# A change to a kernel

A Trainium2 kernel in raw Bass. Each change is traced through the code before it is run; then its result is given, and at the end why.

## The inputs

From the reference program:

~~~python
kernel_name = 'mk_perceiver_d1_seqx_r8_b7f3fa'
~~~

The reference program's inputs, by name, type and shape:

~~~text
x: float32 [16, 64, 128]
ctx_1024: float32 [16, 1601, 128]
L0_xattn_Wq: float32 [128, 128]
L0_xattn_bq: float32 [128]
L0_xattn_Wk: float32 [128, 128]
L0_xattn_bk: float32 [128]
L0_xattn_Wv: float32 [128, 128]
L0_xattn_bv: float32 [128]
L0_xattn_Wo: float32 [128, 128]
L0_xattn_bo: float32 [128]
L0_attn_ln1_w: float32 [128]
L0_attn_ln1_b: float32 [128]
L0_attn_ln2_w: float32 [128]
L0_attn_ln2_b: float32 [128]
L0_attn_in_proj_w: float32 [644, 128]
L0_attn_conv_w: float32 [384, 4]
L0_attn_conv_b: float32 [384]
L0_attn_dt_bias: float32 [4]
L0_attn_A_log: float32 [4]
L0_attn_D_param: float32 [4]
L0_attn_norm_w: float32 [256]
L0_attn_out_proj_w: float32 [128, 256]
L0_attn_fc_w: float32 [512, 128]
L0_attn_fc_b: float32 [512]
L0_attn_proj_w: float32 [128, 512]
L0_attn_proj_b: float32 [128]
L0_ffn_centroid: float32 [8, 128]
L0_ffn_Wg: float32 [8, 128, 342]
L0_ffn_bg: float32 [8, 342]
L0_ffn_W1: float32 [8, 128, 342]
L0_ffn_b1: float32 [8, 342]
L0_ffn_W2: float32 [8, 342, 128]
L0_ffn_b2: float32 [8, 128]
~~~

## The kernel

This version passes the check below. Parts that the changes do not touch are left out, as marked.

~~~python
from contextlib import ExitStack
import concourse.bass as bass
from concourse import mybir
ALU = mybir.AluOpType
ACT = mybir.ActivationFunctionType
AX = mybir.AxisListType
F32 = mybir.dt.float32
BF16 = mybir.dt.bfloat16
P = 128
B, LQ, LK = 16, 64, 1601
H, HD = 16, 8
T = B * LQ
NT = T // P
EPS = 1e-5
G = 4
# ... lines 16 to 21 left out
LKP = NK * P
LKS = 1632
VW, VH = GH * HD + 2, GH - 1
NPROB, NSCORE, NSLOT, NQ = 4, 3, 3, 4
PREFETCH = 3
# ... lines 27 to 33 stand in the diff
V_CW, V_CB, V_D, V_NW, V_FCB = 9, 21, 24, 26, 28
V_BQL = 32
NV = 36
R_BV, R_BO, R_PB, R_ALOG, R_DTB = 0, 128, 256, 384, 388
NR = 392
MH = 4
E, NH, HT = 8, 3, 114
# ... lines 41 to 43 left out
def units_at(i, k):
    found = []
    for b in (i + 1, i + 2):
        lead = {1: 0, 2: 3}.get(b, LEAD)
        found += [(b, u) for u in range(16) if 1 <= b < B and
                  NK * (b - 1) - lead + (lead + 8) * u // 16 == NK * i + k]
    return found
def keys_at(i, k):
    steps = K_STEPS if i else (9, 11)
    return [(i + PREFETCH, steps.index(k))] if k in steps and i + PREFETCH < B else []
def turn_step(i):
    return 9 if i else 10
def tail_at(i, k):
    at = NK * (i - B + 2) + k - TAIL
# ... lines 58 to 60 left out
TOKENS = (0, P, 512, T)
# ... lines 62 to 68 left out
def ring_order():
    order = [("k", 0, 0), ("k", 0, 1), ("x", 0, 0), ("q", 0, 0)]
    order += [("m", 0, u) for u in range(16)] + [("t", 0, 0), ("v", 2, 0), ("v", 2, 1)]
    for i in range(B):
        for k in range(NK):
            order += [("m",) + unit for unit in units_at(i, k)[:1]]
            if k in V_STEPS and 0 < i < B - 2:
# ... lines 76 to 78 left out
            if k == turn_step(i) and i + 1 < B:
# ... lines 80 to 82 left out
RING = {what: n for n, what in enumerate(ring_order())}
# ... lines 84 to 91 left out
def attention(nc, A, keep):
    with ExitStack() as ctx:
        def sb(name, shape, dt=F32):
            return ctx.enter_context(nc.sbuf_tensor(name, shape, dt))
# ... lines 96 to 210 left out
        def _(sp):
# ... lines 212 to 216 left out
            def load_later():
                for to, of in ((keep.iota, A["iota"]), (keep.wo, A["wo"]), (keep.win, A["win"]),
                               (keep.wout, A["wout"]), (keep.wfc, A["wfc"]), (keep.wproj, A["wproj"])):
                    sp.dma_start(to[:], of).then_inc(s_later, 16)
                sp.dma_start(keep.rows[:], A["rows"].to_broadcast([P, NR])).then_inc(s_later, 16)
            sp.wait_ge(s_init, 6)
            for half in HALVES:
                sp.dma_start(k_stack[half + TERM:half + TERM + 2, :, :, :], ones_in[:, :]).then_inc(s_ones, 16)
# ... lines 225 to 237 stand in the diff
                n, done = b % NSLOT, s_stack[b % NSLOT]
                if b >= NSLOT:
                    sp.wait_ge(s_score, 2 * NK * (b - NSLOT + 1))
                if b == 0:
# ... lines 242 to 244 left out
                for t in range(2):
                    if t:
                        at_step(i, H_STEP)
# ... lines 248 to 250 left out
                at_step(i, L_STEP)
# ... lines 252 to 264 left out
            def load_experts(i, k, m, r):
                if m < 2:
                    sp.wait_ge(s_split, B - 1)
                else:
                    sp.wait_ge(s_expert, 2 * (m - 1))
                at_step(i, k)
                rows = slice(32 * r, 32 * r + 32)
                sp.dma_start(ctx_in[rows, m % 2, 0:4 * NH * HT],
                             A["wgu"][rows, 2 * m:2 * m + 2].rearrange("p e g c -> p (e g c)")).then_inc(
                    s_stage[m % 2], 16)
            for i in range(-2, B):
                if i + 2 < B:
                    stack(i, i + 2)
                if i == -2:
                    load(i, 2)
                if i == -1:
                    load(i, 3)
# ... lines 282 to 288 stand in the diff
                    for r in range(4):
                        load_experts(i, 4 + r, 0, r)
                    load_experts(i, 8, 1, 0)
                if i == B - 3:
                    for r in range(4):
                        load_experts(i, 4 + r, 2, r)
# ... lines 295 to 300 stand in the diff
                if i == B - 3:
                    for r in range(1, 4):
                        load_experts(i, 9 + r, 3, r)
            sp.wait_ge(s_later, 7 * 16)
        @block.gpsimd
        def _(pool):
# ... lines 307 to 309 left out
            pool.tensor_tensor(wkv_hi[:], wkv[:], one[:].unsqueeze(2).to_broadcast([P, 2, P]),
                               ALU.mult).then_inc(s_wsplit, 1)
            pool.wait_ge(s_wsplit, 1)
            pool.tensor_tensor(wkv_lo[:], wkv[:], wkv_hi[:], ALU.subtract).then_inc(s_wsplit, 1)
            def split(b):
# ... lines 315 to 321 left out
                else:
                    made = [RING["v", b - 2, 1]] + ([RING["k", b - 2, 1]] if b > 4 else [])
                    if b == 4:
                        spare_made(pool, ("k", 2, 3))
                    pool.wait_ge(s_wide, 1 + max(made))
                pool.tensor_tensor(ctx_hi[:, n, 0:LK], ctx_in[:, n, :], one[:].to_broadcast([P, LK]),
                                   ALU.mult).then_inc(s_splithi, 1)
                pool.wait_ge(s_splithi, b)
                pool.tensor_tensor(ctx_lo[:, n, 0:LK], ctx_in[:, n, :], ctx_hi[:, n, 0:LK],
                                   ALU.subtract).then_inc(s_split, 1)
            def split_keys(b):
# ... lines 333 to 337 left out
                pool.tensor_tensor(k_hi[:, 0:LK], k_full[:, 0:LK], one[:].to_broadcast([P, LK]),
                                   ALU.mult).then_inc(s_khi, 1)
                pool.wait_ge(s_khi, b)
                pool.tensor_tensor(k_lo[:, 0:LK], k_full[:, 0:LK], k_hi[:, 0:LK], ALU.subtract).then_inc(s_klo, 1)
            def lay_queries(b):
# ... lines 343 to 348 left out
                for r in range(2):
                    pool.tensor_scalar(q_cur[:, b % NQ, :, r, :], q_terms[:, :, LQ * b:LQ * b + LQ],
                                       keep.marks[:, r:r + 1], None, ALU.mult).then_inc(s_qcur, 1)
            def low_queries(what):
                _, part, g = what
                toks = slice(TOKENS[part], TOKENS[part + 1])
                spare_emptied(pool, what)
                pool.tensor_tensor(q_terms[:, g, toks], q_full[:, g, toks], q_terms[:, g, toks],
                                   ALU.subtract).then_inc(s_qlow, 1)
# ... lines 358 to 370 left out
            for i in range(B):
                if i + 4 < B:
                    split(i + 4)
                if i + PREFETCH < B:
                    split_keys(i + PREFETCH)
                    lay_queries(i + PREFETCH)
            def split_experts(m):
                pool.wait_ge(s_stage[m % 2], 64 * (m // 2 + 1))
                got = ctx_in[:, m % 2, 0:4 * NH * HT]
                hi = keep.w_hi[:, 2 * m:2 * m + 2].rearrange("p e g c -> p (e g c)")
                lo = keep.w_lo[:, 2 * m:2 * m + 2].rearrange("p e g c -> p (e g c)")
                pool.tensor_tensor(hi, got, one[:].to_broadcast([P, 4 * NH * HT]), ALU.mult).then_inc(s_expert, 1)
                pool.wait_ge(s_expert, 2 * m + 1)
                pool.tensor_tensor(lo, got, hi, ALU.subtract).then_inc(s_expert, 1)
# ... lines 385 to 388 left out
            pool.tensor_tensor(keep.x[:], keep.x[:], keep.rows[:, R_BO:R_BO + P].unsqueeze(1).to_broadcast(
                [P, NT, P]), ALU.add).then_inc(s_xbias, 1)
            pool.tensor_tensor(keep.delta[:], keep.ident[:, 0:LQ].unsqueeze(1).to_broadcast([P, 8, LQ]),
                               keep.ident[:, LQ:P].unsqueeze(1).to_broadcast([P, 8, LQ]), ALU.add).then_inc(s_laid, 1)
            for c in range(2):
                pool.tensor_scalar(keep.skip[:, c, :], keep.ident[:], keep.vecs[:, V_D + c:V_D + c + 1], None,
                                   ALU.mult).then_inc(s_laid, 1)
            for c in range(2):
                pool.tensor_scalar(keep.wout[:, c, :], keep.wout[:, c, :], keep.vecs[:, V_NW + c:V_NW + c + 1], None,
                                   ALU.mult).then_inc(s_laid, 1)
            pool.wait_ge(s_selin, 16)
            pool.tensor_copy(keep.sel[:].rearrange("k h c -> k (h c)"), sel_in).then_inc(s_laid, 1)
# ... lines 401 to 404 left out
        def _(pe):
# ... lines 406 to 413 left out
            def turned_tokens(out, part):
                first = TOKENS[part]
# ... lines 416 to 467 left out
            def maxima(b, u):
                g, part = u // 4, u % 4
# ... lines 470 to 596 left out
        def _(act):
            for to, of in ((keep.vecs, A["vecs"]), (keep.marks, A["marks"])):
                act.dma_start(to[:], of).then_inc(s_const, 16)
# ... lines 600 to 613 left out
            def normalise(t):
                nc.scalar.activation(xn[:, t, :], keep.x[:, t, :], ACT.Identity, bias=shift_x[:, t:t + 1],
                                     scale=rstd[:, t:t + 1]).then_inc(s_xn, 1)
            def first_high():
                w = filled(act, ("q", 0, 0))
                for g in range(G):
                    last = nc.scalar.activation(q_terms[:, g, 0:P], wide[:, w, P * g:P * g + P], ACT.Identity,
                                                bias=keep.vecs[:, V_BQL + g:V_BQL + g + 1],
                                                scale=keep.marks[:, M_LOW:M_LOW + 1])
                last.then_inc(s_qhigh0, 1)
            def empty_spare(what):
# ... lines 625 to 627 left out
                if kind == "v":
                    nk = min(4, NK - 4 * j)
                    to = values[:, b % NSLOT, 4 * j:4 * j + nk, :].rearrange("p k (g c) -> p k g c", g=G)
# ... lines 631 to 638 left out
                else:
# ... lines 640 to 643 left out
                    else:
                        nc.scalar.activation(q_terms[:, j, toks], got, ACT.Identity,
                                             bias=keep.vecs[:, V_BQL + j:V_BQL + j + 1],
                                             scale=keep.marks[:, M_LOW:M_LOW + 1]).then_inc(s_qhigh0, 1)
# ... lines 648 to 656 left out
            nc.scalar.activation(rstd[:], rstd[:], ACT.Sqrt).then_inc(s_sqrt, 1)
# ... lines 658 to 690 left out
            for i in range(B):
                for k in range(NK):
                    m, step = keys_of(k), NK * i + k
                    for p in range(2):
# ... lines 695 to 697 left out
                        nc.scalar.activation(
                            probs[0:m, step % NPROB, :].rearrange("r (g p c) -> r p g c", g=G, p=2)[:, p],
                            score[0:m, (2 * step + p) % NSCORE, :].rearrange("r (g c) -> r g c", g=G), ACT.Exp,
                            scale=HD ** -0.5).then_inc(s_exp, 1)
# ... lines 702 to 707 left out
        def _(dve):
# ... lines 709 to 715 left out
            for half, there in enumerate((s_head, s_ctx[0])):
# ... lines 717 to 719 left out
                dve.tensor_tensor(ctx_lo[:, 0, ks], ctx_in[:, 0, ks], ctx_hi[:, 0, ks],
                                  ALU.subtract).then_inc(s_low0, 1)
            def first_low_keys(half):
# ... lines 723 to 725 left out
                dve.scalar_tensor_tensor(
# ... lines 727 to 729 left out
                    op0=ALU.add, op1=ALU.subtract).then_inc(s_klo0, 1)
# ... lines 731 to 742 left out
            dve.tensor_scalar(rstd[:], mean_var[:, :, 1], EPS, None, ALU.add).then_inc(s_stat, 1)
# ... lines 744 to 746 left out
            dve.scalar_tensor_tensor(out=shift_x[:], in0=mean_var[:, :, 0], scalar=-1.0, in1=rstd[:],
                                     op0=ALU.mult, op1=ALU.mult).then_inc(s_norm, 1)
# ... lines 749 to 777 left out
            def shifts(b):
# ... lines 779 to 783 left out
                dve.scalar_tensor_tensor(out=shift[:, :], in0=shift_hi[:, :],
                                         scalar=keep.marks[0:16, M_SIGN:M_SIGN + 1], in1=wide[0:16, w, 0:P],
                                         op0=ALU.mult, op1=ALU.add).then_inc(s_shift, 1)
                dve.wait_ge(s_shift, b + 1)
                dve.sem_inc(s_by_dve, 1)
            small = [0]
# ... lines 790 to 792 left out
            def settle():
                dve.wait_ge(s_small, small[0])
            def divide(p):
# ... lines 796 to 812 left out
                dve.tensor_tensor(o_tok[:, both, :], o_tok[:, both, :],
                                  keep.rows[:, R_BV:R_BV + P].unsqueeze(1).to_broadcast([P, 2, P]),
                                  ALU.add).then_inc(s_otok, 1)
# ... lines 816 to 881 left out
            dve.wait_ge(s_small, small[0])
def mamba_mlp(nc, A, keep):
    with ExitStack() as ctx:
        def sb(name, shape, dt=F32):
            return ctx.enter_context(nc.sbuf_tensor(name, shape, dt))
# ... lines 887 to 912 left out
        sel, ident_bf, delta, wout_n = keep.sel, keep.ident_bf, keep.delta, keep.wout
# ... lines 914 to 926 left out
        hid = conv
# ... lines 928 to 952 left out
        def _(sp):
            sp.dma_start(keep.w2[:], A["w2"]).then_inc(s["w"], 16)
# ... lines 955 to 959 left out
        def _(pool):
            for t in range(NT):
                pool.wait_ge(s["sq"], t // 4 + 1)
                pool.tensor_scalar(u[:, t, :], x1[:, t, :], mean_var[:, t, 0:1], rstd12[:, 0, t:t + 1],
                                   ALU.subtract, ALU.mult).then_inc(s["u"], 1)
            pool.memset(keep.ones[:], 1.0).then_inc(s["cen"], 1)
            pool.wait_ge(s["w"], 64)
            pool.tensor_tensor(keep.cent_sq[:], keep.cent[:], keep.cent[:], ALU.mult).then_inc(s["cen"], 1)
        @block.tensor
        def _(pe):
# ... lines 970 to 1016 left out
            def spread(c):
# ... lines 1018 to 1020 left out
                for t in range(2):
                    for h in range(MH):
                        at = LQ * (MH * t + h)
                        for b in range(2):
                            first = P * (2 * c + t) + LQ * b
# ... lines 1026 to 1040 left out
            def overlap(h):
                pe.wait_ge(s["silu"], 4 * h + 4)
                for t in range(4 * h, 4 * h + 4):
                    for b in range(2):
                        first = P * t + LQ * b
# ... lines 1046 to 1135 left out
            last.then_inc(s["dots"], 1)
            turn_v(2, 1, TURN_BANK[1])
        @block.scalar
        def _(act):
            def root(n, buf):
                if n > 1:
                    act.wait_ge(s["var"], n - 1)
                nc.scalar.activation(buf, buf, ACT.Sqrt).then_inc(s["sq"], 1)
            def turned(n, h, w, b):
                act.wait_ge(s["vt"], 2 * n + h + 1)
                nc.scalar.activation(vT[:, half(h)], bank(h), ACT.Identity, bias=vecs[:, b:b + 1],
                                     scale=vecs[:, w:w + 1]).then_inc(s["vtc"], 1)
            def last_tap(h, c):
                act.wait_ge(s["mm"], 3 * h + c + 1)
                nc.scalar.activation(conv[:, c, half(h)], bank(MM_BANK[h][c]), ACT.Identity,
                                     bias=vecs[:, V_CB + c:V_CB + c + 1],
                                     scale=vecs[:, V_CW + 4 * c + 3:V_CW + 4 * c + 4]).then_inc(s["tap"], 1)
# ... lines 1153 to 1179 left out
            nc.scalar.activation(decay[:], decay[:], ACT.Exp, bias=keep.marks[:, M_FIRST:M_FIRST + 1],
                                 scale=-1.0).then_inc(s["dts"], 1)
# ... lines 1182 to 1200 left out
            def rms_root(h):
                act.wait_ge(s["r"], 2 * h + 2)
                nc.scalar.activation(rms[:, 4 * h:4 * h + 4], rms[:, 4 * h:4 * h + 4], ACT.Sqrt).then_inc(s["rq"], 1)
# ... lines 1204 to 1225 left out
        def _(dve):
# ... lines 1227 to 1250 left out
            def norm_apply(src, h, n, scales):
                dve.wait_ge(s["sq"], n)
                for t in range(4 * h, 4 * h + 4):
                    dve.tensor_scalar(v[:, t, :], src[:, t, :], mean_var[:, t, 0:1], scales[:, t:t + 1],
                                      ALU.subtract, ALU.mult).then_inc(s["ln"], 1)
            dve.memset(ones[:], 1.0).then_inc(s["ones"], 1)
            def divide_last():
# ... lines 1258 to 1269 left out
                dve.tensor_tensor(o_tok[:], o_tok[:],
                                  rows[:, R_BV:R_BV + P].unsqueeze(1).to_broadcast([P, 2, P]),
                                  ALU.add).then_inc(s["o"], 1)
            def residual_last():
                dve.wait_ge(s["att"], 1)
                dve.tensor_tensor(x1[:, 6:8, :], x1[:, 6:8, :],
                                  bank(7)[:, 0:2 * P].rearrange("p (t c) -> p t c", t=2), ALU.add).then_inc(s["x1"], 1)
            def second_moments():
# ... lines 1278 to 1290 left out
                dve.tensor_tensor(both, w, a, ALU.mult).then_inc(s["var"], 1)
# ... lines 1292 to 1311 left out
            def step(ins):
                n[0] += 1
                ins.then_inc(s["dts"], 1)
                dve.wait_ge(s["dts"], n[0])
# ... lines 1316 to 1338 left out
            step(dve.tensor_tensor(decay[:], dt[:], per_head(a_exp[:, 0:MH]), ALU.mult))
# ... lines 1340 to 1343 left out
            for part in range(3):
                to = decay_parts[:, :, MH * part:MH * part + MH]
                if part < 2:
                    count(dve.tensor_copy(to, rest[:]))
                    settle()
                    dve.tensor_tensor(decay_rest[:], rest[:], to, ALU.subtract).then_inc(s["dp"], 1)
                    dve.wait_ge(s["dp"], part + 1)
                    rest = decay_rest
                else:
                    dve.tensor_copy(to, rest[:]).then_inc(s["dp"], 1)
            convolve(1, 2)
            def scan(c):
                dve.wait_ge(s["bcc"], c + 1)
                dve.tensor_tensor_scan(gain[:, c % 2, :], decay_all[:, c % 2, :],
                                       delta[:].rearrange("p c q -> p (c q)"), 0.0,
                                       ALU.mult, ALU.add).then_inc(s["scan"], 1)
            def mixed(c):
# ... lines 1361 to 1365 left out
                for t in (2 * c, 2 * c + 1):
                    dve.tensor_tensor(mix[:, t, :, :], gain[:, c % 2, 256 * (t % 2):256 * (t % 2) + 256].rearrange(
                        "p (h q) -> p h q", h=MH), cb_out(t).unsqueeze(1).to_broadcast(
                        [P, MH, LQ]), ALU.mult).then_inc(s["mix"], 1)
                for t in (2 * c, 2 * c + 1):
                    dve.wait_ge(s["xt"], t + 1)
                    dve.tensor_tensor(dtx[:, t, :].rearrange("p (h c) -> p h c", h=MH),
                                      pt[:, t % 2, 0:2 * P].rearrange("p (h c) -> p h c", h=MH),
                                      dt[:, t, :].unsqueeze(2).to_broadcast([P, MH, 64]),
                                      ALU.mult).then_inc(s["dtx"], 1)
            def gated(h):
                dve.wait_ge(s["zsil"], 2 * h + 2)
                dve.wait_ge(s["ya"], h + 1)
                for c in range(2):
# ... lines 1380 to 1382 left out
                    dve.tensor_tensor(by_batch(y), got, by_batch(zg), ALU.mult).then_inc(s["yc"], 1)
            def rms_request(h):
                tiles = slice(4 * h, 4 * h + 4)
                dve.wait_ge(s["out"], h + 1)
                dve.tensor_scalar(rms[:, tiles], bank(RMS_BANK[h])[:, tiles], 1.0 / 256, EPS,
                                  ALU.mult, ALU.add).then_inc(s["r"], 1)
                dve.wait_ge(s["r"], 2 * h + 1)
                dve.reciprocal(rms[:, tiles], rms[:, tiles]).then_inc(s["r"], 1)
            def joined(h):
                dve.wait_ge(s["rq"], h + 1)
                for t in range(4 * h, 4 * h + 4):
                    dve.scalar_tensor_tensor(out=y1[:, t, :], in0=ps[:, CB_SLOT, tok(t)], scalar=rms[:, t:t + 1],
                                             in1=u[:, t, :], op0=ALU.mult, op1=ALU.add).then_inc(s["y1"], 1)
# ... lines 1396 to 1415 left out
            one_by_one(lambda: dve.tensor_tensor(keep.x[:], x1[:], y1[:], ALU.add),
                       lambda: dve.tensor_tensor(keep.x[:], keep.x[:], rows[:, R_PB:R_PB + P].unsqueeze(
                           1).to_broadcast([P, NT, P]), ALU.add))
            for h in range(2):
                def add(t):
                    dve.wait_ge(s["pr"], t + 1)
                    one_by_one(lambda: dve.tensor_tensor(keep.x[:, t, :], keep.x[:, t, :],
                                                         bank(FC_BANK[h][t % 4])[:, 0:P], ALU.add))
                norm_request(keep.x, h, add)
                norm_apply(keep.x, h, 5 + h, rstd)
            dve.wait_ge(s["dots"], 1)
            count(dve.tensor_copy(keep.dots[:], bank(2)[:, 0:5 * E]))
            one_by_one(lambda: dve.tensor_tensor(keep.norms[:], rstd[:], rstd[:], ALU.mult),
                       lambda: dve.scalar_tensor_tensor(out=keep.norms[:], in0=mean_var[:, :, 1], scalar=float(P),
                                                        in1=keep.norms[:], op0=ALU.mult, op1=ALU.mult))
# ... lines 1431 to 1433 left out
            dve.tensor_tensor(keep.t_lo[:, half(0)], keep.tT[:, half(0)], keep.t_hi[:, half(0)],
                              ALU.subtract).then_inc(s["tsp"], 1)
def experts(nc, A, keep, out):
    with ExitStack() as ctx:
        def sb(name, shape, dt=F32):
            return ctx.enter_context(nc.sbuf_tensor(name, shape, dt))
# ... lines 1440 to 1442 left out
            return ctx.enter_context(nc.semaphore(name))
        tT, ident = keep.tT, keep.ident
        bgu, b2, cent = keep.bgu, keep.b2, keep.cent
        acc = keep.x
# ... lines 1447 to 1457 stand in the diff
        we = sb("we", [P, NT, E])
        weT = sb("weT", [E, NT, P])
        gate = sb("gate", [HT, 2, 512])
        hid = sb("hid_e", [HT, NH, 512])
        hid_hi = sb("hid_hi", [HT, 2, 2, NH, 512], BF16)
        hid_lo = sb("hid_lo", [HT, 2, 2, NH, 512], BF16)
        w2_hi = sb("w2_hi", [HT, E, NH, P], BF16)
        w2_lo = sb("w2_lo", [HT, E, NH, P], BF16)
        one = sb("one3", [HT, 1])
        gu = pb("gu", [P, 2, 2, 512])
        down = pb("down", [P, 2, 512])
        small = pb("small", [P, 2, 512])
        names = "w one gb sp nrm rt top te sel weT wtc gu gate hid hi lo w2s down acc b2"
# ... lines 1471 to 1474 left out
        def per_expert(eng, up, last, route):
            route(0)
            up(0, 0, 0, None, None)
            route(1)
            up(0, 1, 0, (0, 0, 0), None)
            route(2)
            up(1, 0, 1, (0, 1, 0), (0, 0, 0))
            route(3)
            def body(e, par, more):
                up(e, 1, par, (e, 0, par), (e - 1, 1, 1 - par))
                if more:
                    up(e + 1, 0, 1 - par, (e, 1, par), (e, 0, par))
            with eng.Fori(0, E // 2 - 1) as j:
                body(j * 2 + 1, 1, True)
                body(j * 2 + 2, 0, True)
# ... lines 1490 to 1504 stand in the diff
                if step == 0:
                    for t in range(4):
                        last = pe.matmul(small[:, 0, E * t:E * t + E], tT[:, tok(4 + t)], cent[:],
                                         start=True, stop=True)
                    last.then_inc(s["nrm"], 1)
                if step == 3:
                    pe.wait_ge(s["sel"], 1)
                    for t in range(NT):
                        last = pe.transpose(small[0:E, t // 4, tok(t % 4)], we[:, t, :], ident[:])
                    last.then_inc(s["weT"], 1)
                if step == 4:
                    pe.wait_ge(s["wtc"], 2)
                    for t in range(NT):
                        last = pe.matmul(small[:, t // 4, tok(t % 4)], weT[:, t, :], b2[:], start=True, stop=True)
                    last.then_inc(s["b2"], 1)
            def finish(e, h, par, part):
                if part == 0:
                    pe.wait_ge(s["lo"], e * 6 + (3 * h + 3 + 3))
                    pe.wait_ge(s["acc"], e * 2 + (h + 1))
                    if h == 0:
                        pe.wait_ge(s["w2s"], e * 2 + 2)
                w_hi2, w_lo2 = of_expert(w2_hi, e), of_expert(w2_lo, e)
                for t in (2 * part, 2 * part + 1):
                    o = down[:, h, P * t:P * t + P]
                    for n in range(NH):
                        hi, lo = hid_hi[:, par, h, n, P * t:P * t + P], hid_lo[:, par, h, n, P * t:P * t + P]
                        pe.matmul(o, hi, w_hi2[:, n, :], start=(n == 0), stop=False)
                        pe.matmul(o, hi, w_lo2[:, n, :], start=False, stop=False)
# ... lines 1533 to 1538 stand in the diff
                half = slice(512 * h, 512 * h + 512)
                for n in range(NH):
                    w = (3 * h + n) % 2
                    pe.wait_ge(s["hid"], e * 6 + (3 * h + n + 1))
                    for k in range(2):
                        o = gu[0:HT, w, k, :]
                        hi = w_hi[:, bass.ds(e, 1), k, HT * n:HT * n + HT].rearrange("p e c -> p (e c)")
                        lo = w_lo[:, bass.ds(e, 1), k, HT * n:HT * n + HT].rearrange("p e c -> p (e c)")
                        pe.matmul(o, hi, t_hi[:, half], start=True, stop=False)
                        pe.matmul(o, hi, t_lo[:, half], start=False, stop=False)
                        last = pe.matmul(o, lo, t_hi[:, half], start=False, stop=True)
                    last.then_inc(s["gu"], 1)
                    if n == 0 and before:
                        finish(*before, 1)
                    if n == NH - 1 and prev:
# ... lines 1554 to 1561 stand in the diff
            pool.memset(one[:], 1.0).then_inc(s["one"], 1)
            pool.wait_ge(s["one"], 1)
            def split(e):
                got = of_expert(keep.w2, e)
                pool.tensor_tensor(of_expert(w2_hi, e), got, one[:].unsqueeze(2).to_broadcast([HT, NH, P]),
                                   ALU.mult).then_inc(s["w2s"], 1)
                pool.wait_ge(s["w2s"], e * 2 + 1)
                pool.tensor_tensor(of_expert(w2_lo, e), got, of_expert(w2_hi, e), ALU.subtract).then_inc(s["w2s"], 1)
            def low(e, h, par, prev, before):
                for n in range(NH):
                    pool.wait_ge(s["hi"], e * 6 + (3 * h + n + 1))
                    if isinstance(e, int) and e == E - 1 and h == 1 and n == NH - 1:
                        return
                    pool.tensor_tensor(hid_lo[:, par, h, n, :], hid[:, n, :], hid_hi[:, par, h, n, :],
                                       ALU.subtract).then_inc(s["lo"], 1)
                if h == 1 and not isinstance(e, int):
                    split(e + 1)
            pool.sem_inc(s["lo"], 3)
            split(0)
            split(1)
            per_expert(pool, low, lambda: None, lambda step: None)
        @block.scalar
# ... lines 1584 to 1594 stand in the diff
                        nc.scalar.copy(weT[:, 4 * h:4 * h + 4, :].rearrange("p t c -> p (t c)"),
                                       small[0:E, h, :]).then_inc(s["wtc"], 1)
            def high(e, h, par, n):
                act.wait_ge(s["hid"], e * 6 + (3 * h + n + 3))
                nc.scalar.copy(hid_hi[:, par, h, n, :], hid[:, n, :]).then_inc(s["hi"], 1)
            def gates(e, h, par, prev, before):
                if h == 0:
                    nc.scalar.copy(gate_bias[:, par, :], bgu[:, bass.ds(e, 1), 0, :].rearrange(
                        "p e c -> p (e c)")).then_inc(s["gb"], 1)
                    act.wait_ge(s["gb"], e + 1)
                for n in range(NH):
                    w = (3 * h + n) % 2
                    act.wait_ge(s["gu"], e * 6 + (3 * h + n + 1))
                    act.wait_ge(s["hid"], e * 6 + (3 * h + n + 1))
                    nc.scalar.activation(gate[:, w, :], gu[0:HT, w, 0, :], ACT.Silu,
                                         bias=gate_bias[:, par, n:n + 1]).then_inc(s["gate"], 1)
                    if n:
# ... lines 1612 to 1618 stand in the diff
            dve.sem_inc(s["acc"], 2)
            second = slice(512, 1024)
            dve.tensor_copy(t_hi[:, second], tT[:, second]).then_inc(s["sp"], 1)
            dve.wait_ge(s["sp"], 1)
            dve.tensor_tensor(t_lo[:, second], tT[:, second], t_hi[:, second], ALU.subtract).then_inc(s["sp"], 1)
            n = [0]
            def step(ins):
                n[0] += 1
                ins.then_inc(s["rt"], 1)
                dve.wait_ge(s["rt"], n[0])
            def per_expert_of(ap):
                return ap.to_broadcast([P, NT, E])
            def route(part):
                if part == 0:
                    for h in range(2):
                        if h:
# ... lines 1635 to 1680 stand in the diff
                    w = (3 * h + n) % 2
                    dve.wait_ge(s["gate"], e * 6 + (3 * h + n + 1))
                    dve.wait_ge(s["lo"], e * 6 + (3 * h + n + 1))
                    dve.scalar_tensor_tensor(
                        out=hid[:, n, :], in0=gu[0:HT, w, 1, :],
                        scalar=bgu[:, bass.ds(e, 1), 1, n:n + 1].rearrange("p e c -> p (e c)"),
# ... lines 1687 to 1698 stand in the diff
def program(nc, A, out):
    with ExitStack() as ctx:
        def sb(name, shape, dt=F32):
            return ctx.enter_context(nc.sbuf_tensor("keep_" + name, shape, dt))
        keep = Keep()
        keep.x = sb("x", [P, NT, P])
        keep.ident = sb("ident", [P, P])
        keep.marks = sb("marks", [P, 5])
        keep.vecs = sb("vecs", [P, NV])
        keep.rows = sb("rows", [P, NR])
        keep.iota = sb("iota", [P, E])
        keep.sums = sb("sums", [P, GH, T])
        keep.wo = sb("wo", [P, P])
        keep.win = sb("win", [P, 644])
        keep.wout = sb("wout", [P, 2, P])
        keep.wfc = sb("wfc", [P, 4 * P])
        keep.wproj = sb("wproj", [P, 4, P])
        keep.w_hi = sb("w_hi", [P, E, 2, NH * HT], BF16)
        keep.w_lo = sb("w_lo", [P, E, 2, NH * HT], BF16)
        keep.delta = sb("delta", [P, 8, LQ])
        keep.skip = sb("skip", [P, 2, P])
        keep.sel = sb("sel", [3 * MH, MH, P], BF16)
        keep.ident_bf = sb("ident_bf", [P, P], BF16)
        keep.stats = sb("stats", [P, NT, 6])
        keep.mean_var = sb("mean_var", [P, NT, 2])
        keep.rstd12 = sb("rstd12", [P, 2, NT])
        keep.var12 = sb("var12", [P, NT])
        attention(nc, A, keep)
        keep.tT = sb("tT", [P, T])
        keep.bgu = sb("bgu", [HT, E, 2, NH])
        keep.b2 = sb("b2", [E, P])
        keep.cent = sb("cent", [P, E])
        keep.cent_sq = sb("cent_sq", [P, E])
        keep.ones = sb("ones", [P, P])
        keep.norms = sb("norms", [P, NT])
        keep.dots = sb("dots", [P, 5 * E])
        keep.t_hi = sb("t_hi", [P, T], BF16)
        keep.t_lo = sb("t_lo", [P, T], BF16)
        keep.w2 = sb("w2", [HT, E, NH, P])
        mamba_mlp(nc, A, keep)
        experts(nc, A, keep, out)
def lay_out(a):
# ... lines 1741 to 1767 left out
    return {
# ... lines 1769 to 1774 left out
        "iota": np.tile(np.arange(E, dtype=f), (P, 1)),
        "sel": c(np.broadcast_to(np.tile(np.eye(MH, dtype=f), (3, 1))[:, :, None], (3 * MH, MH, P))),
# ... lines 1777 to 1786 left out
        "bgu": c(np.stack([g["ffn_bg"], g["ffn_b1"]], 0).reshape(2, E, NH, HT).transpose(3, 1, 0, 2)),
        "w2": c(g["ffn_W2"].reshape(E, NH, HT, P).transpose(2, 0, 1, 3)),
        "b2": c(g["ffn_b2"]),
    }
def kernel(**inputs):
# ... lines 1792 to 1801 left out
    return np.asarray(r.results[0]["out_0"]).reshape(B, LQ, P)
~~~

## The check

Each version is built for the chip and then run in the instruction-level simulator with its race detector on. The run must end, and the outputs must be finite and agree with the reference within bounds. A version can fail by a data race, a semaphore race, a deadlock, NaN or inf, wrong values, a read of memory that it has not written, or a refusal by the build. The simulator fills memory that was never written with NaN and refuses most reads of bytes that still belong to an earlier tile.

## Change 1, to the kernel above

~~~diff
--- before.py
+++ after.py
@@ -27,7 +27,7 @@
 LEAD = 5
 M_LOW, M_SIGN, M_FIRST = 2, 3, 4
 V_STEPS, K_STEPS = (2, 5), (6, 8)
-H_STEP, L_STEP, C_STEP = 1, 3, 5
+H_STEP, L_STEP, C_STEPS = 1, 3, (8, 9, 11, 12)
 TAIL = 10
 NSPARE = 4
 V_BK, V_BQ, V_LN1W, V_LN1B, V_LN2W, V_LN2B = 0, 1, 5, 6, 7, 8
@@ -225,13 +225,13 @@
             def at_step(i, k):
                 if i >= 1:
                     sp.wait_ge(s_score, 2 * (NK * i + k))
-            def load(i, b):
+            def load(i, b, quarters=range(4)):
                 if b == 2:
                     sp.wait_ge(s_low0, 2)
                 else:
                     sp.wait_ge(s_split, b - 2)
-                for r in range(4):
-                    at_step(i, C_STEP + r)
+                for r in quarters:
+                    at_step(i, C_STEPS[r])
                     rows = slice(32 * r, 32 * r + 32)
                     sp.dma_start(ctx_in[rows, b % 2, :], A["ctx"][rows, b, :]).then_inc(s_ctx[b % 2], 16)
             def stack(i, b):
@@ -282,7 +282,7 @@
                 if i == 0:
                     load_later()
                 if 4 <= i + 5 < B:
-                    load(i, i + 5)
+                    load(i, i + 5, (0, 1))
                 if i == B - 4:
                     sp.dma_start(sel_in, A["sel"].rearrange("k h c -> k (h c)")).then_inc(s_selin, 16)
                 if i == B - 4:
@@ -295,6 +295,8 @@
                     load_experts(i, 8, 3, 0)
                 if 1 <= i + 1 < B:
                     put_shift(i + 1)
+                if 4 <= i + 5 < B:
+                    load(i, i + 5, (2, 3))
                 if i == B - 4:
                     for r in range(1, 4):
                         load_experts(i, 9 + r, 1, r)
@@ -1447,11 +1449,10 @@
         gate_bias = sb("gate_bias", [HT, 2, NH])
         t_hi, t_lo, norms = keep.t_hi, keep.t_lo, keep.norms
         w_hi, w_lo = keep.w_hi, keep.w_lo
-        dist2 = sb("dist2", [P, NT, E])
+        dist = sb("dist", [P, NT, E])
         top = sb("top", [P, NT, 8])
         top_i = sb("top_i", [P, NT, 8], mybir.dt.uint32)
         top_f = sb("top_f", [P, NT, 2])
-        far = sb("far", [P, NT, 2])
         wts = sb("wts", [P, NT, 2])
         gap = sb("gap", [P, NT])
         pick = sb("pick", [P, NT, E])
@@ -1490,15 +1491,17 @@
             route(4)
             body(E - 1, 1, False)
             last()
+        def last_out(t):
+            return (down[:, 1] if t < 2 else small[:, 0])[:, P * (t % 2):P * (t % 2) + P]
         def of_expert(buf, e):
             return buf[:, bass.ds(e, 1)].rearrange("p e n c -> p (e n) c")
         @block.sync
         def _(sp):
             rows_out = out.rearrange("(t p) d -> p t d", p=P)
-            for h in range(2):
-                sp.wait_ge(s["acc"], 2 * E + 1 + h)
-                sp.dma_start(rows_out[:, 4 * h:4 * h + 4, :], acc[:, 4 * h:4 * h + 4, :]).then_inc(s["w"], 16)
-            sp.wait_ge(s["w"], 2 * 16)
+            for first, tiles, weighed in ((0, 4, 1), (4, 2, 3), (6, 2, 5)):
+                sp.wait_ge(s["acc"], 2 * E + weighed)
+                sp.dma_start(rows_out[:, first:first + tiles, :], acc[:, first:first + tiles, :]).then_inc(s["w"], 16)
+            sp.wait_ge(s["w"], 3 * 16)
         @block.tensor
         def _(pe):
             def route(step):
@@ -1533,6 +1536,25 @@
                         last = pe.matmul(o, lo, w_hi2[:, n, :], start=False, stop=(n == NH - 1))
                 if part:
                     last.then_inc(s["down"], 1)
+            def finish_last():
+                w_hi2, w_lo2 = of_expert(w2_hi, E - 1), of_expert(w2_lo, E - 1)
+                pe.wait_ge(s["lo"], 6 * E + 2)
+                pe.wait_ge(s["acc"], 2 * E)
+                pe.wait_ge(s["sel"], 2)
+                for t in range(4):
+                    o = last_out(t)
+                    for n in range(NH - 1):
+                        hi, lo = hid_hi[:, 1, 1, n, P * t:P * t + P], hid_lo[:, 1, 1, n, P * t:P * t + P]
+                        pe.matmul(o, hi, w_hi2[:, n, :], start=(t % 2 == 0 and n == 0), stop=False,
+                                  skip_group_check=True)
+                        pe.matmul(o, hi, w_lo2[:, n, :], start=False, stop=False, skip_group_check=True)
+                        pe.matmul(o, lo, w_hi2[:, n, :], start=False, stop=False, skip_group_check=True)
+                pe.wait_ge(s["hid"], 6 * E + 2)
+                for t in range(4):
+                    last = pe.matmul(last_out(t), hid[:, NH - 1, P * t:P * t + P], keep.w2[:, E - 1, NH - 1, :],
+                                     start=False, stop=True, skip_group_check=True)
+                    if t % 2:
+                        last.then_inc(s["down"], 1)
             def up(e, h, par, prev, before):
                 if isinstance(e, int) and e == 0 and h == 1:
                     pe.wait_ge(s["sp"], 2)
@@ -1554,8 +1576,7 @@
                         finish(*prev, 0)
             def last_ones():
                 finish(E - 1, 0, 1, 1)
-                finish(E - 1, 1, 1, 0)
-                finish(E - 1, 1, 1, 1)
+                finish_last()
             per_expert(pe, up, last_ones, route)
         @block.gpsimd
         def _(pool):
@@ -1584,11 +1605,8 @@
         def _(act):
             def route(step):
                 if step == 0:
-                    act.wait_ge(s["top"], NT + 1)
-                    nc.scalar.activation(far[:], far[:], ACT.Sqrt).then_inc(s["te"], 1)
-                if step == 1:
-                    act.wait_ge(s["rt"], 5)
-                    nc.scalar.activation(gap[:], gap[:], ACT.Tanh, scale=0.5).then_inc(s["te"], 1)
+                    act.wait_ge(s["rt"], 4)
+                    nc.scalar.activation(dist[:], dist[:], ACT.Sqrt).then_inc(s["te"], 1)
                 if step == 3:
                     act.wait_ge(s["weT"], 1)
                     for h in range(2):
@@ -1612,7 +1630,10 @@
                         high(e, h, par, n - 1)
                     elif prev:
                         high(*prev, NH - 1)
-            per_expert(act, gates, lambda: high(E - 1, 1, 1, NH - 1), route)
+                    if n == 0 and h == 1 and isinstance(e, int) and e == 0:
+                        act.wait_ge(s["rt"], 5)
+                        nc.scalar.activation(gap[:], gap[:], ACT.Tanh, scale=0.5).then_inc(s["te"], 1)
+            per_expert(act, gates, lambda: None, route)
         @block.vector
         def _(dve):
             dve.sem_inc(s["hid"], 2)
@@ -1635,46 +1656,52 @@
                             dve.wait_ge(s["nrm"], 1)
                         dots = small[:, 0, 0:4 * E] if h else keep.dots[:, E:5 * E]
                         step(dve.scalar_tensor_tensor(
-                            out=dist2[:, 4 * h:4 * h + 4, :], in0=dots.rearrange("p (t e) -> p t e", e=E),
+                            out=dist[:, 4 * h:4 * h + 4, :], in0=dots.rearrange("p (t e) -> p t e", e=E),
                             scalar=-2.0, in1=keep.dots[:, 0:E].unsqueeze(1).to_broadcast([P, 4, E]),
                             op0=ALU.mult, op1=ALU.add))
-                    step(dve.tensor_tensor(dist2[:], dist2[:], per_expert_of(norms[:].unsqueeze(2)), ALU.add))
-                    step(dve.tensor_scalar(dist2[:], dist2[:], 1e-12, None, ALU.max))
-                    for t in range(NT):
-                        dve.max(top[:, t, :], dist2[:, t, :]).then_inc(s["top"], 1)
-                    dve.wait_ge(s["top"], NT)
-                    dve.tensor_copy(far[:], top[:, :, 0:2]).then_inc(s["top"], 1)
-                    for t in range(NT):
-                        last = dve.max_index(top_i[:, t, :], top[:, t, :], dist2[:, t, :])
-                    last.then_inc(s["top"], 1)
-                    dve.wait_ge(s["te"], 1)
-                    step(dve.tensor_tensor(gap[:], far[:, :, 1], far[:, :, 0], ALU.subtract))
+                    step(dve.tensor_tensor(dist[:], dist[:], per_expert_of(norms[:].unsqueeze(2)), ALU.add))
+                    step(dve.tensor_scalar(dist[:], dist[:], 1e-12, None, ALU.max))
                 if part == 4:
                     dve.wait_ge(s["b2"], 1)
                     dve.wait_ge(s["acc"], 2 * E - 1)
                     dve.tensor_tensor(acc[:], acc[:], small[:].rearrange("p h (t c) -> p (h t) c", c=P),
                                       ALU.add).then_inc(s["sel"], 1)
                     dve.wait_ge(s["sel"], 2)
-                if part != 2:
-                    return
-                dve.wait_ge(s["top"], NT + 2)
-                step(dve.tensor_copy(top_f[:], top_i[:, :, 0:2]))
-                dve.wait_ge(s["te"], 2)
-                step(dve.tensor_scalar(wts[:, :, 0], gap[:], -0.5, 0.5, ALU.mult, ALU.add))
-                step(dve.tensor_scalar(wts[:, :, 1], gap[:], 0.5, 0.5, ALU.mult, ALU.add))
-                for k, to in ((0, pick), (1, we)):
-                    step(dve.tensor_tensor(to[:], per_expert_of(keep.iota[:].unsqueeze(1)),
-                                           per_expert_of(top_f[:, :, k:k + 1]), ALU.is_equal))
-                    step(dve.tensor_tensor(to[:], to[:], per_expert_of(wts[:, :, k:k + 1]), ALU.mult))
-                dve.tensor_tensor(we[:], we[:], pick[:], ALU.add).then_inc(s["sel"], 1)
-                dve.wait_ge(s["sel"], 1)
+            def choose(h, n):
+                if (h, n) == (0, 1):
+                    dve.wait_ge(s["te"], 1)
+                    for t in range(NT):
+                        dve.max(top[:, t, :], dist[:, t, :]).then_inc(s["top"], 1)
+                    dve.wait_ge(s["top"], NT)
+                    step(dve.tensor_tensor(gap[:], top[:, :, 1], top[:, :, 0], ALU.subtract))
+                elif (h, n) == (0, 2):
+                    for t in range(NT):
+                        last = dve.max_index(top_i[:, t, :], top[:, t, :], dist[:, t, :])
+                    last.then_inc(s["top"], 1)
+                elif (h, n) == (1, 0):
+                    dve.wait_ge(s["top"], NT + 1)
+                    step(dve.tensor_copy(top_f[:], top_i[:, :, 0:2]))
+                    for k, to in ((0, pick), (1, we)):
+                        step(dve.tensor_tensor(to[:], per_expert_of(keep.iota[:].unsqueeze(1)),
+                                               per_expert_of(top_f[:, :, k:k + 1]), ALU.is_equal))
+                elif (h, n) == (1, 1):
+                    dve.wait_ge(s["te"], 2)
+                    step(dve.tensor_scalar(wts[:, :, 0], gap[:], -0.5, 0.5, ALU.mult, ALU.add))
+                    step(dve.tensor_scalar(wts[:, :, 1], gap[:], 0.5, 0.5, ALU.mult, ALU.add))
+                elif (h, n) == (1, 2):
+                    for k, to in ((0, pick), (1, we)):
+                        step(dve.tensor_tensor(to[:], to[:], per_expert_of(wts[:, :, k:k + 1]), ALU.mult))
+                    dve.tensor_tensor(we[:], we[:], pick[:], ALU.add).then_inc(s["sel"], 1)
+                    dve.wait_ge(s["sel"], 1)
+            def weigh_tile(e, h, t, made):
+                k = 4 * h + t
+                return dve.scalar_tensor_tensor(
+                    out=acc[:, k, :], in0=made,
+                    scalar=we[:, k, bass.ds(e, 1)], in1=acc[:, k, :], op0=ALU.mult, op1=ALU.add)
             def weigh(e, h, par):
                 dve.wait_ge(s["down"], e * 2 + (h + 1))
                 for t in range(4):
-                    k = 4 * h + t
-                    last = dve.scalar_tensor_tensor(
-                        out=acc[:, k, :], in0=down[:, h, P * t:P * t + P],
-                        scalar=we[:, k, bass.ds(e, 1)], in1=acc[:, k, :], op0=ALU.mult, op1=ALU.add)
+                    last = weigh_tile(e, h, t, down[:, h, P * t:P * t + P])
                 last.then_inc(s["acc"], 1)
             def hidden(e, h, par, prev, before):
                 for n in range(NH):
@@ -1687,12 +1714,13 @@
                         in1=gate[:, w, :], op0=ALU.add, op1=ALU.mult).then_inc(s["hid"], 1)
                     if n == 0 and before:
                         weigh(*before)
+                    if isinstance(e, int) and e == 0:
+                        choose(h, n)
             def last_ones():
-                dve.wait_ge(s["hi"], 6 * E)
-                dve.tensor_tensor(hid_lo[:, 1, 1, NH - 1, :], hid[:, NH - 1, :], hid_hi[:, 1, 1, NH - 1, :],
-                                  ALU.subtract).then_inc(s["lo"], 1)
                 weigh(E - 1, 0, 1)
-                weigh(E - 1, 1, 1)
+                for t in range(4):
+                    dve.wait_ge(s["down"], 2 * E + t // 2)
+                    weigh_tile(E - 1, 1, t, last_out(t)).then_inc(s["acc"], 1)
             per_expert(dve, hidden, last_ones, route)
 class Keep:
     pass
~~~

### Trace

1. Hunks in order.
 - `C_STEP` becomes `C_STEPS = (8, 9, 11, 12)`.
 - `load` takes `quarters`. It touches `ctx_in`, `s_ctx`, `s_split`, `s_score`.
 - The main loop calls `load(i, i + 5, (0, 1))` where it was, and `(2, 3)` after `put_shift`.
 - `dist2` becomes `dist` [P, NT, E]; `far` goes.
 - `last_out(t)` names `down[:, 1]` for t < 2 and `small[:, 0]` for t = 2, 3. The output leaves in three DMAs on `acc` and `w`.
 - PE gains `finish_last` (waits on `lo`, `acc`, `sel`, `hid`; increments `down`), used in `last_ones` in place of two `finish` calls.
 - Act: Sqrt on `dist` after `rt` 4; Tanh moves into `gates`; the last callback `high(E - 1, 1, 1, NH - 1)` becomes `lambda: None`.
 - DVE: top-2 selection moves into `choose`; `weigh_tile` is factored out; `last_ones` loses its wait on `hi` and the last `hid_lo` subtract.

2. Context loads: can the later quarters block the sync queue? NK is 13, since 1601 keys need 13 tiles. For i = -1, `at_step` does not wait, and `load(-1, 4, ...)` waits `s_split` 2 both times. For i = 5, b = 10, the waits are `s_split` 8, then `s_score` 2*(65+8) = 146 and 148, then `put_shift(6)`, then 152 and 154. For i = 10, b = 15, the quarters wait at 276, 278, 282, 284. The scores of batch i need keys split several pool iterations earlier: `split_keys(i + PREFETCH)`, PREFETCH 3. `split(b)` runs at pool iteration b - 4, after the last quarter. No cycle shows. The body of `put_shift` is left out, so its waits are not judged.

3. Are the `ctx_in` bytes free? Each call repeats `sp.wait_ge(s_split, b - 2)`, so both halves follow the split of b - 2, the slot's previous user. The expert loads start at i = 12, after the last load at i = 10, and wait `s_split` 15. This closes.

4. Distances on DVE, part 0: two `scalar_tensor_tensor` steps, an add and a max make `rt` 1, 2, 3, 4. Act's `act.wait_ge(s["rt"], 4)` then precedes the Sqrt on `dist`, and `te` becomes 1. In `choose(0, 1)` DVE waits `te` 1 before `dve.max`, eight increments on `top`, then waits 8 and makes `gap` at `rt` 5. `dist` is written by DVE, rewritten by Act and read by DVE, every handover with a wait.

5. Tanh: does Act block DVE? Act reaches `act.wait_ge(s["rt"], 5)` in `gates(0, 1)` at n = 0. By then all three gates of h = 0 have been issued, and DVE reaches `rt` 5 at h = 0, n = 1. `high(0, 0, 0, 2)` before it needs `hid` 5: initial 2 plus three. DVE needs `te` 2 only in `choose(1, 1)`, which follows its own wait on gate 5. No cycle.

6. `choose` counts: max_index adds one to `top`, giving 9 = NT + 1, which `choose(1, 0)` awaits. Then `rt` runs 6 for `top_f`, 7 and 8 for `pick` and `we`, 9 and 10 for `wts`, 11 and 12 for the products, then `sel` 1. `weigh(0, 0)` first reads `we` in `hidden(1, 0)`, after that. PE's route 3 waits `sel` 1. The weights 0.5 -/+ 0.5*tanh(gap/2) are the former formula. Sound.

7. `finish_last` on banks: `small[:, 0]` was last read by the b2 addition, which DVE increments to `sel` 2; PE waits `s["sel"], 2`. `down[:, 1]` was last read by `weigh(6, 1)`. `acc` starts at 2, so after that weigh it is 2 + 14 = 16, and PE waits 2E = 16. The start flag is set only for t % 2 == 0, n == 0. The Trainium skill's page on PSUM says a first_mm clears the bits of the whole bank in the quadrants written, so the odd tile's first matmul overwrites and the even tile's sums are kept, since neither bank is started again. Good.

8. `finish_last` on operands: `lo` starts at 3. Pool adds 42 for experts 0..6, 3 for (7, 0) and 2 for (7, 1), which is 50 = 6E + 2. `hid` starts at 2 and ends at 50, the value awaited before the fp32 matmul of `hid[:, 2, ...]` with `keep.w2[:, 7, 2, :]`. Both have 114 partitions and are in SBUF as fp32. Legal and written.

9. Closing counts: `finish(7, 0, 1, 1)` takes `down` to 15; `finish_last` takes it to 16 after t = 1 and 17 after t = 3. DVE waits 16, 16, 17, 17. `acc` becomes 17 after `weigh(7, 0)`, then 18, 19, 20, 21. Sync waits 17, 19, 21 and writes tiles 0-3, 4-5, 6-7. `w` ends at 48. These match.

10. The removed `high` call: who still waits for its increment? `hi` is incremented only in `high`. Its calls per half-pass are: at n = 0 `high(*prev, 2)`, at n = 1 and 2 `high(..., n - 1)`. The first, (0, 0), has no prev, so it gives two; each of the other fifteen gives three. Total 47. The removed call supplied number 48, which the old DVE line `dve.wait_ge(s["hi"], 6 * E)` also used. That DVE wait is removed, but Pool's `low` is untouched:
 `pool.wait_ge(s["hi"], e * 6 + (3 * h + n + 1))`
 `if isinstance(e, int) and e == E - 1 and h == 1 and n == NH - 1: return`
 The wait stands before the return.

11. By hand for Pool's last trip, `low(7, 1, 1, ...)`: n = 0 awaits 46, n = 1 awaits 47 and subtracts (`lo` 50), n = 2 awaits 42 + 3 + 2 + 1 = 48. Act's last `gates(7, 1)` produces 45 at n = 0, 46 at n = 1, 47 at n = 2, then its callback does nothing. Could `hi` start above 0? The creation lines (1471 to 1474) are left out. The printed preloads are `lo` 3, `hid` 2 and `acc` 2, and no printed line increments `hi` otherwise. Pool's first wait, `hi` 1 for n = 0, is what orders the read of the first `hid_hi`, which only a start at zero makes true. So the value 48 is never reached.

12. Does anything rescue it? PE, DVE, Act and sync can all finish, because `lo` 50 is issued at n = 1. Pool alone stays on its wait, so the run cannot end. It is independent of schedule.

13. Weighing: the routing, the shared banks and the split output check out, and the context loads show no fault in printed lines. The stranded Pool wait for the 48th `hi` is certain and nothing earlier was found failing. The forecast is a hang at the end of the experts block.

Verdict before the run: it deadlocks (chance of passing: 3 in 100).

### Result

The version deadlocked.

~~~text
DeadlockException: Deadlock detected!
simulate(): machine quiescent with 5 timeline(s) still parked — deadlock:
  The program has branches, so an instruction said to be still to come may never run.
  Core 0: PL is stuck at I-10881 (UnconditionalBranch, just after kernel.py:1596): e_hi (Sem216) is 47 and must be >= 48. Everything found on this core that adds to it has run; ACT I-10512 (TensorCopy, kernel.py:1617) is the last in program order.
  Core 0: PE is stuck at I-10887 (EventSemaphore, just after kernel.py:1554): barrier_Pool_Activation_PE_DVE_SP_release (Sem97) is 0 and must be >= 1. PL I-10894 (EventSemaphore) would add 4, but comes 3 instructions after I-10881, where PL is stuck.
  Core 0: SP is stuck at I-10891 (EventSemaphore, just after kernel.py:1503): barrier_Pool_Activation_PE_DVE_SP_release (Sem97) is 0 and must be >= 1. PL I-10894 (EventSemaphore) would add 4, but comes 3 instructions after I-10881, where PL is stuck.
  Core 0: DVE is stuck at I-10889 (EventSemaphore, just after kernel.py:1698): barrier_Pool_Activation_PE_DVE_SP_release (Sem97) is 0 and must be >= 1. PL I-10894 (EventSemaphore) would add 4, but comes 3 instructions after I-10881, where PL is stuck.
  Core 0: ACT is stuck at I-10885 (EventSemaphore, just after kernel.py:1617): barrier_Pool_Activation_PE_DVE_SP_release (Sem97) is 0 and must be >= 1. PL I-10894 (EventSemaphore) would add 4, but comes 3 instructions after I-10881, where PL is stuck.
~~~

## Trying a fix

Steps 10 to 12 found this fault: PL is parked because `e_hi` is 47 and must be >= 48. The four barrier waits follow from it. In `low`, the return for the last slice must precede the `hi` wait, since nothing there reads that slice's `hid_hi`.

~~~diff
--- before.py
+++ after.py
@@ -1591,7 +1591,7 @@
             def low(e, h, par, prev, before):
                 for n in range(NH):
-                    pool.wait_ge(s["hi"], e * 6 + (3 * h + n + 1))
                     if isinstance(e, int) and e == E - 1 and h == 1 and n == NH - 1:
                         return
+                    pool.wait_ge(s["hi"], e * 6 + (3 * h + n + 1))
                     pool.tensor_tensor(hid_lo[:, par, h, n, :], hid[:, n, :], hid_hi[:, par, h, n, :],
                                        ALU.subtract).then_inc(s["lo"], 1)
~~~

Pool now ends after awaiting `hi` 47 and raising `lo` to 50, the value `finish_last` awaits. No instruction loses protection, because the skipped wait guarded only a return. The closing counts 17 on `down` and 21 on `acc` are unchanged. The other engines already reached the barrier, so a late hang is unlikely. What remains is mostly a wrong value seen when outputs are compared. Chance of passing: 93 in 100.

The patched version passed the check.

The run confirms that the fault is gone and that no second fault stood behind it within the check's bounds; the patched version was not run on a chip. The patch cures the fault: it drops a wait that guarded only a `return`, keeps those before the subtracts, and gives up no overlap and no part of the change. Putting back Act's last `high` call would also supply the 48th increment, but it would copy a slice of `hid_hi` that nothing reads any more, so the return in `low` did not have to be moved for the run to end. No run tested the change's other hunks alone.

## Why change 1 failed

The deciding rule comes from the code's arithmetic and the message: a wait above the total of its increments never passes. In the first kernel the same wait and `return` stood in this order, and the Act callback `high(E - 1, 1, 1, NH - 1)` protected them. A chip would be harmed too, since the Trainium skill's page on debugging hangs lists unsatisfiable semaphore waits as a cause; the failing version was not run there.

The trace in hindsight. The forecast of the trace was right, and by the real cause. Step 10 decided it, and step 11 gave the counts that the message bears out.

Step 12 is false where it says "PE, DVE, Act and sync can all finish": their work in the block ends, but five timelines are parked, four of them on the barrier release behind Pool.

Step 11 left the creation lines of `hi` open; the reported total, with all found adders run, settles a start at zero. Step 2 set aside the unprinted body of `put_shift`; the patched version ran to its end with it. That pass also agrees with the closing counts of steps 8 and 9.

To carry over. When a change drops any call that increments a semaphore, recount that semaphore's total and compare it with every remaining wait on every engine, including a wait that stands before an early `return` and guards no work.
